# A change to a kernel

A Trainium2 kernel in Tile for eight cores. Each change is traced through the code before it is run; then its result is given, and at the end why.

## The inputs

From the reference program:

~~~python
kernel_name = 'mk_flamingo_gated_d1_seqx_r4_93889f'
~~~

The reference program's inputs, by name, type and shape, before any split over the cores:

~~~text
x: bfloat16 [32, 112, 256]
ctx_512: bfloat16 [32, 375, 128]
g_xattn: bfloat16 [1]
g_ffn: bfloat16 [1]
L0_xattn_Wq: bfloat16 [256, 1024]
L0_xattn_Wk: bfloat16 [128, 1024]
L0_xattn_Wv: bfloat16 [128, 1024]
L0_xattn_Wo: bfloat16 [1024, 256]
L0_xattn_bo: bfloat16 [256]
L0_ffn_router_w: bfloat16 [256, 14]
L0_ffn_rms_w: bfloat16 [14, 256]
L0_ffn_w1: bfloat16 [14, 256, 512]
L0_ffn_w2: bfloat16 [14, 512, 256]
L0_ffn_rms_w_s: bfloat16 [2, 256]
L0_ffn_w1_s: bfloat16 [2, 256, 512]
L0_ffn_w2_s: bfloat16 [2, 512, 256]
~~~

## The kernel

This version passes the check below.

~~~python
import concourse.tile as tile
import concourse.bass as bass
from concourse import mybir
from concourse.masks import make_identity
from concourse.libnrt import PhysicalAddress, logical_to_physical_core_id
from concourse.kernels.custom_comms.operand import get_peer_info
BF = mybir.dt.bfloat16
F32 = mybir.dt.float32
I32 = mybir.dt.int32
AF = mybir.ActivationFunctionType
ALU = mybir.AluOpType
AX = mybir.AxisListType
ET = mybir.EngineType
PSUM = bass.MemoryType.PSUM
NB, NT, D = 4, 112, 256
NTOK = NB * NT
NM, KV = 375, 128
MC = 125
NH, HD = 16, 64
NE, NR, HID = 16, 14, 512
CAP = 128
NBLK = -(-NTOK // CAP)
SL = 2 * NTOK
BLK = 128
NK = SL // BLK
LN_EPS, RMS_EPS, GATE_EPS = 1e-5, 1.1920929e-07, 1e-9
AXES = ("core_a", "core_b", "hbm")
def input_shard_spec():
    return {"x": (AXES, None, None), "ctx_512": (AXES, None, None)}
def kernel(tc, ins, outs):
    nc = tc.nc
    V, A, G, T, SP = nc.vector, nc.scalar, nc.gpsimd, nc.tensor, nc.sync
    out = outs[0]
    with tc.tile_pool(name="const", bufs=1) as cp, tc.tile_pool(name="work", bufs=2) as wp, \
            tc.tile_pool(name="pj", bufs=2, space=PSUM) as pj, \
            tc.manual_schedule(engines={ET.PE, ET.DVE, ET.Activation, ET.Pool}):
        apc = tc.tile_pool(name="att", bufs=1)
        ap = apc.__enter__()
        xt = cp.tile([NT, NB, D], BF, name="xt")
        ct = ap.tile([MC, NB, 3, KV], BF, name="ct")
        wk = ap.tile([128, 1024], BF, name="wk")
        wv = ap.tile([128, 1024], BF, name="wv")
        wq = ap.tile([128, 2, 1024], BF, name="wq")
        gx = cp.tile([128, 2], BF, name="gx")
        bo = cp.tile([128, D], BF, name="bo")
        rtw = cp.tile([128, 2, NR], BF, name="rtw")
        rws = cp.tile([NE, D], BF, name="rws")
        wo = cp.tile([128, 8, D], BF, name="wo")
        w1 = cp.tile([128, NE, 2, HID], BF, name="w1")
        w2 = cp.tile([128, NE, 4, D], BF, name="w2")
        cx = ins["ctx_512"][:, :, :].rearrange("b (p c) d -> p b c d", c=3)
        A.dma_start(out=xt[:], in_=ins["x"][:, :, :].rearrange("b n d -> n b d"))
        SP.dma_start(out=wk[:], in_=ins["L0_xattn_Wk"][:, :])
        A.dma_start(out=ct[:, 0:2], in_=cx[:, 0:2])
        SP.dma_start(out=wv[:], in_=ins["L0_xattn_Wv"][:, :])
        A.dma_start(out=ct[:, 2:4], in_=cx[:, 2:4])
        SP.dma_start(out=wq[:], in_=ins["L0_xattn_Wq"][:, :].rearrange("(k p) f -> p k f", p=128))
        SP.dma_start(out=gx[:, 0:1], in_=ins["g_xattn"][:].rearrange("(a b) -> a b", a=1).to_broadcast([128, 1]))
        SP.dma_start(out=gx[:, 1:2], in_=ins["g_ffn"][:].rearrange("(a b) -> a b", a=1).to_broadcast([128, 1]))
        SP.dma_start(out=bo[:], in_=ins["L0_xattn_bo"][:].rearrange("(a b) -> a b", a=1).to_broadcast([128, D]))
        SP.dma_start(out=rtw[:], in_=ins["L0_ffn_router_w"][:, :].rearrange("(k p) e -> p k e", p=128))
        SP.dma_start(out=rws[0:NR], in_=ins["L0_ffn_rms_w"][:, :])
        SP.dma_start(out=rws[NR:NE], in_=ins["L0_ffn_rms_w_s"][:, :])
        SP.dma_start(out=wo[:], in_=ins["L0_xattn_Wo"][:, :].rearrange("(k p) f -> p k f", p=128))
        for e in [14, 15] + list(range(NR)):
            s1 = ins["L0_ffn_w1"][e] if e < NR else ins["L0_ffn_w1_s"][e - NR]
            s2 = ins["L0_ffn_w2"][e] if e < NR else ins["L0_ffn_w2_s"][e - NR]
            SP.dma_start(out=w1[:, e], in_=s1.rearrange("(k p) f -> p k f", p=128))
            SP.dma_start(out=w2[:, e], in_=s2.rearrange("(k p) f -> p k f", p=128))
        cold = ap.tile([128, 128], BF, name="cold")
        V.memset(cold[:], 0.0)
        ident = cp.tile([128, 128], BF, name="ident")
        make_identity(nc, ident[:])
        A.preload_act_table_set("natural_log_exp_and_others")
        ones = cp.tile([128, 128], BF, name="ones")
        G.memset(ones[:], 1.0)
        mhalf = cp.tile([128, NB], F32, name="mhalf")
        G.memset(mhalf[:], -0.5)
        onef = cp.tile([128, 1], F32, name="onef")
        G.memset(onef[:], 1.0)
        tg = cp.tile([128, 2], F32, name="tg")
        rwf = cp.tile([128, 2, NE], F32, name="rwf")
        load = {"A": 0.0, "V": 0.0}
        def evac(out_, in_, n):
            ca, cv = 0.05 + n * 0.833e-3, 0.07 + n * 1.04e-3
            if load["A"] + ca <= load["V"] + cv:
                load["A"] += ca
                A.copy(out_, in_)
            else:
                load["V"] += cv
                V.tensor_copy(out_, in_)
        xT = ap.tile([128, 2, NTOK], BF, name="xT")
        cT = ap.tile([128, NB * NM], BF, name="cT")
        QT = ap.tile([128, 8, NTOK], BF, name="QT")
        wkT = ap.tile([128, 8, 128], BF, name="wkT")
        QK = ap.tile([128, 2, 8, NTOK], BF, name="QK")
        VT = [ap.tile([MC, 3, NH * HD], BF, name="VT%d" % b) for b in range(NB)]
        xb = cp.tile([NT, NB, D], F32, name="xb")
        x1 = cp.tile([NT, NB, D], F32, name="x1")
        xr = cp.tile([NT, NB, D], BF, name="xr")
        xrT = cp.tile([128, 2, NTOK], BF, name="xrT")
        inv2 = cp.tile([NT, NB], F32, name="inv2")
        oh = cp.tile([NT, NB, 2, NR], BF, name="oh")
        gt = cp.tile([NT, NB, 2, NR], BF, name="gt")
        mask = cp.tile([NT, NB, NR], BF, name="mask")
        gsum = cp.tile([NT, NR], BF, name="gsum")
        gate = cp.tile([NT, NB, 2], F32, name="gate")
        lg = cp.tile([NT, NB, NR], F32, name="lg")
        ex = cp.tile([NT, NB, NR], F32, name="ex")
        m8 = cp.tile([NT, NB, 8], F32, name="m8")
        pos = cp.tile([NT, NB, 2], F32, name="pos")
        off = cp.tile([1, 16], F32, name="off")
        offi = cp.tile([1, 16], I32, name="offi")
        P = cp.tile([NT, NB, SL], BF, name="P")
        PG = cp.tile([NT, NB, SL], BF, name="PG")
        hsh = cp.tile([128, 2, 4, NTOK], BF, name="hsh")
        hs = {e: hsh[:, e - 14] for e in (14, 15)}
        key = cp.tile([1, 2, 32], F32, name="key")
        mvx = cp.tile([NT, NB, 2], F32, name="mvx")
        rsx = cp.tile([NT, NB], F32, name="rsx")
        mv2 = cp.tile([NT, NB, 2], F32, name="mv2")
        big = cp.tile([128, 4 * NT], F32, name="big")
        ok = cp.tile([128, 1], BF, name="ok")
        ci = cp.tile([1, 4], I32, name="ci")
        cw = cp.tile([1, 4], F32, name="cw")
        cf = cp.tile([1, 16], F32, name="cf")
        over = cp.tile([1, NBLK, NR], F32, name="over")
        step = cp.tile([1, NBLK, NR], F32, name="step")
        OT, hj = [None] * NB, []
        def mm(out_, lhsT, rhs, start, stop):
            m = lhsT.shape[-1]
            for r in (slice(0, 64), slice(64, m)):
                T.matmul(out_[r], lhsT[:, r], rhs, start=start, stop=stop, skip_group_check=True)
        def pjt(shape, dt, name):
            return pj.tile(shape, dt, name=name, tag="pj")
        with tc.tile_pool(name="p1", bufs=6, space=PSUM) as p1:
            def p1t(shape, dt, name):
                return p1.tile(shape, dt, name=name, tag="p1")
            def ctx_t(b, eng):
                pt = p1t([128, 3, 128], BF, "ptc")
                for c in range(3):
                    T.transpose(pt[:, c, 0:MC], ct[:, b, c, :], ident[:MC, :MC])
                o = cT[:, b * NM:(b + 1) * NM].rearrange("p (c m) -> p c m", c=3)
                if eng is A:
                    A.copy(o, pt[:, :, 0:MC])
                else:
                    V.tensor_copy(o, pt[:, :, 0:MC])
            def proj_q(j):
                pq = p1t([128, 512], F32, "pq")
                for k in range(2):
                    T.matmul(pq[:, 0:NTOK], wq[:, k, j * 128:(j + 1) * 128], xT[:, k, :], start=(k == 0), stop=(k == 1))
                evac(QT[:, j, :], pq[:, 0:NTOK], NTOK)
            def wk_t(i):
                pt = p1t([128, 4, 128], BF, "ptk")
                for j in range(4):
                    T.transpose(pt[:, j, :], wk[:, (i * 4 + j) * 128:(i * 4 + j + 1) * 128], ident[:])
                evac(wkT[:, i * 4:(i + 1) * 4, :], pt[:], 512)
            def proj_qk(j):
                pq = [p1t([128, 512], F32, "pqk") for o in range(2)]
                for o in range(2):
                    r = slice(o * 64, o * 64 + 64)
                    T.matmul(pq[o][:, 0:NTOK], wkT[r, j, :], QT[r, j, :], start=True, stop=True)
                for o in range(2):
                    evac(QK[:, o, j, :], pq[o][:, 0:NTOK], NTOK)
            def proj_v(b, c, g, p1t=p1t, copy=None):
                pv = p1t([128, 512], F32, "pv")
                (mm if copy else T.matmul)(pv[:MC, :], cT[:, b * NM + c * MC: b * NM + (c + 1) * MC],
                                           wv[:, g * 512:(g + 1) * 512], start=True, stop=True)
                (copy or (lambda o, i: evac(o, i, 512)))(VT[b][:, c, g * 512:(g + 1) * 512], pv[:MC, :])
            def x_t(b, xn):
                pt = p1t([128, 2, NT], BF, "ptx")
                for k in range(2):
                    T.transpose(pt[:, k, :], xn[:, k * 128:(k + 1) * 128], ident[:NT, :NT])
                evac(xT[:, :, b * NT:(b + 1) * NT], pt[:], 2 * NT)
            def warm_up(n):
                pw = p1t([128, 64], F32, "pw")
                for i in range(n):
                    T.matmul(pw[:], cold[:], cold[:, 0:64], start=True, stop=True)
            load["V"] += 0.3
            vs = [(b, c, g) for b in range(NB) for c in range(3) for g in range(2)]
            for b in range(NB):
                st = wp.tile([NT, 6], F32, name="st", bufs=4)
                V.bn_stats(out=st[:], in_=xt[:, b, :])
                V.bn_aggr(out=mvx[:, b, :], in_=st[:])
            G.tensor_scalar_add(rsx[:], mvx[:, :, 1], LN_EPS)
            G.tensor_tensor(rsx[:], rsx[:], mhalf[:NT], op=ALU.pow)
            load["V"] += 2.6
            warm_up(44)
            wk_t(0)
            wk_t(1)
            warm_up(22)
            ctx_t(0, A)
            ctx_t(1, A)
            warm_up(10)
            load["A"] += 0.7
            for v in vs[0:5]:
                proj_v(*v)
            xns = []
            for b in range(NB):
                xn = wp.tile([NT, D], BF, name="xn", bufs=4)
                V.tensor_scalar(xn[:], xt[:, b, :], mvx[:, b, 0:1], rsx[:, b:b + 1], op0=ALU.subtract, op1=ALU.mult)
                xns.append(xn)
            load["V"] += 1.0
            for v in vs[5:9]:
                proj_v(*v)
            for b in range(NB):
                x_t(b, xns[b])
            ctx_t(2, A)
            ctx_t(3, V)
            load["A"] += 0.4
            load["V"] += 0.4
            for v in vs[9:12]:
                proj_v(*v)
            for j in range(8):
                proj_q(j)
                if j:
                    proj_qk(j - 1)
            proj_qk(7)
        euler = cp.tile([NT, NR], F32, name="euler")
        G.memset(euler[:], 2.718281828459045)
        tri = cp.tile([NT, NT], BF, name="tri")
        G.memset(tri[:], 1.0)
        G.affine_select(out=tri[:], in_=tri[:], compare_op=ALU.is_gt, fill=0.0, base=0,
                        pattern=[[1, NT]], channel_multiplier=-1)
        ioti = ap.tile([NT, SL], I32, name="ioti")
        G.iota(ioti[:], pattern=[[1, SL]], base=0, channel_multiplier=0)
        iot = cp.tile([NT, SL], mybir.dt.float16, name="iot")
        G.tensor_copy(iot[:], ioti[:])
        ioe = cp.tile([NT, NR], F32, name="ioe")
        G.tensor_copy(ioe[:], ioti[:, 0:NR])
        G.memset(big[:], 0.0)
        G.memset(cw[:], 0.0)
        G.memset(cf[:], -1e6)
        G.memset(off[:], 0.0)
        G.memset(key[:], -1e6)
        for n in range(NBLK):
            G.memset(step[:, n, :], float(n * CAP))
        A.activation(tg[:], gx[:], AF.Exp, scale=2.0)
        V.tensor_scalar(tg[:], tg[:], 1.0, None, op0=ALU.add)
        V.reciprocal(tg[:], tg[:])
        V.tensor_scalar(tg[:], tg[:], -2.0, 1.0, op0=ALU.mult, op1=ALU.add)
        bog = wp.tile([NT, D], F32, name="bog", bufs=1)
        G.tensor_scalar(bog[:], bo[:NT, :], tg[:NT, 0:1], None, op0=ALU.mult)
        for b in range(NB):
            G.tensor_tensor(xb[:, b, :], bog[:], xt[:, b, :], op=ALU.add)
        py_of = {}
        def out_proj(b, g):
            if g == 0:
                py_of[b] = pjt([128, 512], F32, "py")
            py = py_of[b]
            for j in range(g * 4, g * 4 + 4):
                mm(py[:NT, 0:D], OT[b][:, j, :], wo[:, j, :], start=(j == 0), stop=(j == 7))
            if g == 0:
                return
            V.scalar_tensor_tensor(out=x1[:, b, :], in0=py[:NT, 0:D], scalar=tg[:NT, 0:1], in1=xb[:, b, :],
                                   op0=ALU.mult, op1=ALU.add)
            st = wp.tile([NT, 6], F32, name="st", bufs=4)
            V.bn_stats(out=st[:], in_=x1[:, b, :])
            V.bn_aggr(out=mv2[:, b, :], in_=st[:])
            s = wp.tile([NT, 1], F32, name="s2")
            G.tensor_scalar(s[:], mv2[:, b, 1:2], 1.0 + RMS_EPS, RMS_EPS * LN_EPS, op0=ALU.mult, op1=ALU.add)
            G.tensor_tensor(s[:], s[:], mhalf[:NT, 0:1], op=ALU.pow)
            r = wp.tile([NT, 1], F32, name="r2")
            G.tensor_scalar_add(r[:], mv2[:, b, 1:2], LN_EPS)
            G.tensor_tensor(r[:], r[:], s[:], op=ALU.mult)
            G.tensor_tensor(r[:], r[:], s[:], op=ALU.mult)
            G.tensor_tensor(inv2[:, b:b + 1], r[:], mhalf[:NT, 0:1], op=ALU.pow)
            load["V"] += 0.8
            return s
        def norm2(b, s):
            V.tensor_scalar(xr[:, b, :], x1[:, b, :], mv2[:, b, 0:1], s[:], op0=ALU.subtract, op1=ALU.mult)
            load["V"] += 0.4
        def xr_t(b):
            ptr = pjt([128, 2, NT], BF, "ptr")
            for k in range(2):
                for r in (0, 64):
                    T.transpose(ptr[r:r + 64, k, :], xr[:, b, k * 128 + r:k * 128 + r + 64], ident[:NT, :NT])
            V.tensor_copy(xrT[:, :, b * NT:(b + 1) * NT], ptr[:])
            load["V"] += 0.3
        def choose(lgb, mb, ohb, gtb, maskb):
            ix = wp.tile([NT, 8], mybir.dt.uint32, name="ix")
            ixf = wp.tile([NT, 2], F32, name="ixf")
            V.max_index(out=ix[:], in_max=mb, in_values=lgb)
            V.tensor_copy(ixf[:], ix[:, 0:2])
            i0, i1 = ioe[:].unsqueeze(1).to_broadcast([NT, 2, NR]), ixf[:].unsqueeze(2).to_broadcast([NT, 2, NR])
            V.tensor_tensor(ohb, i0, i1, op=ALU.is_equal)
            V.tensor_tensor(gtb, i0, i1, op=ALU.is_gt)
            V.tensor_tensor(maskb, ohb[:, 0, :], ohb[:, 1, :], op=ALU.add)
        def route(b):
            pl = pjt([NT, NR], F32, "pl")
            for k in range(2):
                mm(pl[:], xrT[:, k, b * NT:(b + 1) * NT], rtw[:, k, :], start=(k == 0), stop=(k == 1))
            V.tensor_copy(lg[:, b, :], pl[:])
            V.max(out=m8[:, b, :], in_=lg[:, b, :])
            choose(lg[:, b, :], m8[:, b, :], oh[:, b], gt[:, b], mask[:, b, :])
            load["V"] += 0.6
        def place():
            with nc.allow_low_precision("small whole numbers"):
                V.tensor_reduce(out=gsum[:], in_=gt[:].rearrange("p b j e -> p e (b j)"), axis=AX.X, op=ALU.add)
            pp = pjt([NT, NB, NR], F32, "pp")
            T.matmul(pp[:], tri[:], mask[:], start=True, stop=False, skip_group_check=True)
            for c in range(NB - 1):
                T.matmul(pp[:, c + 1:, :], ones[:NT, :NT], mask[:, c, :].unsqueeze(1).to_broadcast([NT, NB - 1 - c, NR]),
                         start=False, stop=False, skip_group_check=True)
            T.matmul(pp[:], ones[:NT, :NT], gsum[:].unsqueeze(1).to_broadcast([NT, NB, NR]),
                     start=False, stop=True, skip_group_check=True)
            pm = wp.tile([NT, NB, 2, NR], F32, name="pm", bufs=1)
            V.tensor_tensor(pm[:], oh[:], pp[:].unsqueeze(2).to_broadcast([NT, NB, 2, NR]), op=ALU.mult)
            V.tensor_reduce(out=pos[:], in_=pm[:], axis=AX.X, op=ALU.add)
            return pp
        def offsets(pp):
            V.tensor_scalar(off[:, 0:NR], pp[0:1, 0, :], 0.0, float(SL), op0=ALU.max, op1=ALU.min)
            V.tensor_copy(offi[:, 0:NR], off[:, 0:NR])
        def onehot_a(b, j):
            h = PG[:, b - 2, :]
            A.activation(h, iot[:], AF.Abs, bias=pos[:, b, j:j + 1], scale=-1.0)
            A.activation(h, h, AF.Relu, bias=onef[:NT], scale=-1.0)
            return h
        def onehot(b, out_, gated, half=None):
            if half != 1:
                hj[:] = [wp.tile([NT, SL], BF, name="h%d" % j, bufs=2) for j in range(2)]
            h = hj
            for j in range(2) if half != 1 else ():
                if gated:
                    V.tensor_scalar(h[j][:], iot[:], pos[:, b, j:j + 1], gate[:, b, j:j + 1], op0=ALU.is_equal,
                                    op1=ALU.mult)
                else:
                    V.tensor_scalar(h[j][:], iot[:], pos[:, b, j:j + 1], None, op0=ALU.is_equal)
            if half != 0:
                V.tensor_tensor(out_[:, b, :], h[0][:], h[1][:], op=ALU.add)
            load["V"] += 1.2 if half is None else 0.6
        def gate_exp(b):
            G.tensor_scalar(ex[:, b, :], lg[:, b, :], m8[:, b, 0:1], inv2[:, b:b + 1], op0=ALU.subtract, op1=ALU.mult)
            G.tensor_tensor(ex[:, b, :], euler[:], ex[:, b, :], op=ALU.pow)
        def gates(exb, ohb, gateb, n):
            z = wp.tile([NT, 2, NB], F32, name="z", bufs=1)
            mk = wp.tile([NT, NB, NR], F32, name="mk", bufs=1)
            V.tensor_reduce(out=z[:, 0, 0:n], in_=exb, axis=AX.X, op=ALU.add)
            V.tensor_tensor(mk[:, 0:n], exb, ohb, op=ALU.mult)
            V.tensor_reduce(out=z[:, 1, 0:n], in_=mk[:, 0:n], axis=AX.X, op=ALU.add)
            V.scalar_tensor_tensor(out=z[:, 0, 0:n], in0=z[:, 0, 0:n], scalar=GATE_EPS, in1=z[:, 1, 0:n], op0=ALU.mult,
                                   op1=ALU.add)
            V.tensor_scalar(z[:, 0, 0:n], z[:, 0, 0:n], 1.0, None, op0=ALU.add)
            V.reciprocal(gateb[:, :, 0], z[:, 0, 0:n])
            V.tensor_tensor(gateb[:, :, 1], gateb[:, :, 0], z[:, 1, 0:n], op=ALU.mult)
        def rw_t():
            ptw = pjt([128, 2, NE], BF, "ptw")
            for k in range(2):
                T.transpose(ptw[:, k, :], rws[:, k * 128:(k + 1) * 128], ident[:NE, :NE])
            V.tensor_copy(rwf[:], ptw[:])
        def check_sums():
            t = wp.tile([128, 2], F32, name="ck", bufs=1)
            V.tensor_reduce(out=t[:, 0:1], in_=big[:], axis=AX.X, op=ALU.add)
            V.tensor_reduce(out=t[:NT, 1:2], in_=mv2[:, :, 1], axis=AX.X, op=ALU.add)
            V.scalar_tensor_tensor(out=t[:NT, 0:1], in0=t[:NT, 1:2], scalar=1e-5, in1=t[:NT, 0:1],
                                   op0=ALU.mult, op1=ALU.add)
            V.tensor_scalar(ok[:], t[:, 0:1], 1e25, None, op0=ALU.is_le)
        def check():
            pc = pjt([128, 16], F32, "pc")
            T.matmul(pc[:, 0:1], ones[:], ok[:], start=True, stop=True)
            V.tensor_tensor(cf[:, 0:NR - 1], off[:, 1:NR], off[:, 0:NR - 1], op=ALU.subtract)
            V.tensor_scalar(cf[:, NR - 1:NR], off[:, NR - 1:NR], -1.0, float(SL), op0=ALU.mult, op1=ALU.add)
            V.tensor_scalar(cf[:, 0:NR], cf[:, 0:NR], -float(CAP), None, op0=ALU.add)
            V.tensor_tensor(over[:], cf[:, 0:NR].unsqueeze(1).to_broadcast([1, NBLK, NR]), step[:], op=ALU.is_gt)
            V.tensor_reduce(out=cw[:, 0:1], in_=over[:].rearrange("p a e -> p (a e)"), axis=AX.X, op=ALU.add)
            V.tensor_scalar(cw[:, 1:2], pc[0:1, 0:1], -1.0, 128.0, op0=ALU.mult, op1=ALU.add)
            V.tensor_tensor(cw[:, 2:3], cw[:, 0:1], cw[:, 1:2], op=ALU.add)
            V.tensor_copy(ci[:], cw[:])
        def scale_w1(e, eng=V):
            for k in range(2):
                if eng is A:
                    A.mul(w1[:, e, k, :], w1[:, e, k, :], rwf[:, k, e:e + 1])
                else:
                    eng.tensor_scalar(w1[:, e, k, :], w1[:, e, k, :], rwf[:, k, e:e + 1], None, op0=ALU.mult)
            if eng is V:
                load["V"] += 0.7
        def shared_up(e, b, tag="h"):
            ph = pft(tag, "ph" + tag)
            for j in range(4):
                for k in range(2):
                    T.matmul(ph[:, j * NT:(j + 1) * NT], w1[:, e, k, j * 128:(j + 1) * 128], xrT[:, k, b * NT:(b + 1) * NT],
                             start=(k == 0 and j == 0), stop=(k == 1), skip_group_check=True)
            A.activation(hs[e][:, :, b * NT:(b + 1) * NT], ph[:, 0:4 * NT].rearrange("p (j t) -> p j t", j=4), AF.Silu)
        U = [(b, g, c) for b in range(NB) for g in range(2) for c in range(3)]
        later, late = {}, {}
        def at(i, fn, where=later):
            (where if i < len(U) else later).setdefault(i, []).append(fn)
        with tc.tile_pool(name="pa", bufs=1, space=PSUM, reuse_waits="tile") as pa:
            pt_of, po_of = {}, {}
            def scores(v, defer=False):
                u, o = divmod(v, 2)
                if u >= len(U):
                    return lambda: None
                b, g, c = U[u]
                ps = pa.tile([MC, 4, NT], F32, name="ps", bufs=3)
                mm(ps, cT[:, b * NM + c * MC:b * NM + (c + 1) * MC],
                   QK[:, o, g * 4:(g + 1) * 4, b * NT:(b + 1) * NT], True, True)
                if o == 0:
                    pt_of[u] = wp.tile([MC, 2, 4 * NT], BF, name="pt", bufs=3)
                def exps():
                    A.activation(pt_of[u][:, o, :].rearrange("p (j t) -> p j t", j=4), ps[:], AF.Exp, scale=HD ** -0.5)
                    load["A"] += 0.43
                if defer:
                    return exps
                exps()
            def values(u):
                b, g, c = U[u]
                if c == 0:
                    po_of[b, g] = (pa.tile([128, 4, NT], F32, name="po", bufs=2),
                                   pa.tile([128, 4 * NT], F32, name="pd", bufs=1))
                (po, pd), pt = po_of[b, g], pt_of.pop(u)
                def sums():
                    for o in range(2):
                        r = slice(o * 64, o * 64 + 64)
                        T.matmul(pd[r, :], ones[:MC, 0:64], pt[:, o, :], start=(c == 0), stop=(c == 2),
                                 skip_group_check=True)
                if c:
                    sums()
                for jj in range(4):
                    for o in range(2):
                        h = g * 8 + jj * 2 + o
                        r = slice(o * 64, o * 64 + 64)
                        T.matmul(po[r, jj, :], VT[b][:, c, h * HD:(h + 1) * HD], pt[:, o, jj * NT:(jj + 1) * NT],
                                 start=(c == 0 and jj == 0), stop=(c == 2), skip_group_check=True)
                if c == 0:
                    sums()
            def recip(b, g, between, split):
                if g == 0:
                    OT[b] = wp.tile([128, 8, NT], BF, name="OT")
                rd = wp.tile([128, 4 * NT], F32, name="rd", bufs=3)
                parts = [slice(0, 2 * NT), slice(2 * NT, 4 * NT)] if split else [slice(0, 4 * NT)]
                for r in parts:
                    A.activation(rd[:, r], po_of[b, g][1][:, r], AF.Ln)
                between()
                for i, r in enumerate(parts):
                    A.activation(rd[:, r], rd[:, r], AF.Exp, scale=-1.0)
                    if split:
                        normalise(b, g, rd, (i * 2, i * 2 + 2))
                load["A"] += 0.9
                return rd
            def normalise(b, g, rd, j=(0, 4)):
                V.tensor_tensor(OT[b][:, g * 4 + j[0]:g * 4 + j[1], :], po_of[b, g][0][:, j[0]:j[1], :],
                                rd[:].rearrange("p (j t) -> p j t", j=4)[:, j[0]:j[1], :], op=ALU.mult)
                load["V"] += 0.55
            at(3, rw_t)
            for u, v in zip((0, 1, 2, 3, 4, 5, 6, 8, 9, 11, 14, 15), vs[12:24]):
                at(u, lambda v=v: proj_v(*v, pjt, V.tensor_copy))
            for i, e in enumerate((14, 15)):
                at(5 + i, lambda e=e: scale_w1(e))
            for i, e in enumerate((9, 10, 11, 12, 15, 16, 17, 18, 21, 22)):
                at(e, lambda i=i: scale_w1(i), late)
            box = {}
            for v in range(3):
                scores(v)
            for u, (b, g, c) in enumerate(U):
                for fn in later.pop(u, []):
                    fn()
                scores(2 * u + 3)
                last = scores(2 * u + 4, c == 2)
                values(u)
                for fn in late.pop(u, []):
                    fn()
                if c == 2:
                    rd = recip(b, g, last, u == len(U) - 1)
                    if u < len(U) - 1:
                        at(u + 1, lambda b=b, g=g, rd=rd: normalise(b, g, rd))
                    at(u + 1 + 3 * g, lambda rd=rd: G.tensor_tensor(big[:], big[:], rd[:], op=ALU.add))
                    if g == 1:
                        at(u + 2, lambda b=b: out_proj(b, 0))
                        at(u + 2, lambda b=b: box.update({b: out_proj(b, 1)}), late)
                        at(u + 3, lambda b=b: norm2(b, box[b]), late)
                        at(u + 6 - (b == NB - 1), lambda b=b: xr_t(b))
                        at(u + 8 - (b == NB - 1), lambda b=b: route(b))
                        if b < 2:
                            at(u + 10, lambda b=b: gate_exp(b))
        apc.__exit__(None, None, None)
        with tc.tile_pool(name="pf", bufs=1, space=PSUM, reuse_waits="tile") as pf, \
                tc.tile_pool(name="ffn", bufs=1, reuse_waits="tile") as fp:
            acc = [pf.tile([NT, 2, D], F32, name="acc%d" % i) for i in range(2)]
            def shared_down(b, es=(14, 15)):
                for e in es:
                    for j in range(4):
                        T.matmul(acc[b // 2][:, b % 2, :], hs[e][:, j, b * NT:(b + 1) * NT], w2[:, e, j, :],
                                 start=(e == 14 and j == 0 and b % 2 == 0), stop=False, skip_group_check=True)
            PT = fp.tile([BLK, NK, NTOK], BF, name="PT")
            ysb = fp.tile([BLK, NK, D], BF, name="ysb")
            XT = fp.tile([128, 2, SL + CAP], BF, name="XT")
            yT = fp.tile([128, 2, SL + CAP], BF, name="yT")
            V.memset(XT[:, :, SL:], 0.0)
            hT, pg = {}, {}
            def pft(tag, name):
                return pf.tile([128, 512], F32, name=name, tag=tag, bufs=2)
            def gather(b):
                for i in range(2):
                    for k in range(2):
                        if b == 0:
                            pg[k, i] = pjt([128, 512], F32, "pg") if k else pft("y", "pgy")
                        T.matmul(pg[k, i][:, 0:NTOK], xr[:, b, k * 128:(k + 1) * 128], P[:, b, i * NTOK:(i + 1) * NTOK],
                                 start=(b == 0), stop=(b == NB - 1))
            def gathered():
                for i in range(2):
                    for k in range(2):
                        evac(XT[:, k, i * NTOK:(i + 1) * NTOK], pg[k, i][:, 0:NTOK], NTOK)
            def up(w, o, h):
                ph = pft("h", "ph2")
                for j in range(4):
                    for k in range(2):
                        T.matmul(ph[:, j * CAP:(j + 1) * CAP], w[:, k, j * 128:(j + 1) * 128], XT[:, k, bass.ds(o, CAP)],
                                 start=(k == 0 and j == 0), stop=(k == 1), skip_group_check=True)
                A.activation(h[:], ph[:, 0:4 * CAP].rearrange("p (j c) -> p j c", j=4), AF.Silu)
            def down(w, o, h):
                py = pft("y", "pye")
                for d in range(2):
                    for j in range(4):
                        T.matmul(py[:, d * CAP:(d + 1) * CAP], w[:, j, d * 128:(d + 1) * 128], h[:, j, :],
                                 start=(d == 0 and j == 0), stop=(j == 3), skip_group_check=True)
                V.tensor_copy(yT[:, :, bass.ds(o, CAP)], py[:, 0:2 * CAP].rearrange("p (d c) -> p d c", d=2))
                load["V"] += 0.35
            def pt_t(k):
                pt = pjt([BLK, NTOK], BF, "ptt") if k < 5 else pft("h", "pth")[:].bitcast(BF)[:, 0:NTOK]
                for b in range(NB):
                    T.transpose(pt[:, b * NT:(b + 1) * NT], PG[:, b, k * BLK:(k + 1) * BLK], ident[:NT, :NT])
                evac(PT[:, k, :], pt[:] if k < 5 else pt, NTOK)
            def y_t(k, tag):
                pt = pjt([128, 512], F32, "ptyp") if tag == "p" else pft(tag, "pty" + tag)
                pt = pt[:].bitcast(BF)[:, 0:D]
                for d in range(2):
                    T.transpose(pt[:, d * 128:(d + 1) * 128], yT[:, d, k * BLK:(k + 1) * BLK], ident[:])
                evac(ysb[:, k, :], pt, D)
            left = {}
            for i in sorted(later):
                left[i - len(U)] = later[i]
            def run(i):
                for fn in left.pop(i, []):
                    fn()
            run(0)
            A.preload_act_table_set("silu_and_others")
            shared_up(14, 0)
            shared_up(15, 0)
            shared_up(14, 1, "y")
            shared_up(15, 1, "y")
            run(1)
            shared_down(0)
            shared_up(14, 2)
            shared_up(15, 2)
            run(2)
            gate_exp(2)
            run(3)
            shared_down(1, (14,))
            run(4)
            shared_down(1, (15,))
            run(6)
            gate_exp(3)
            shared_up(14, 3)
            shared_up(15, 3)
            for e in range(10, NR):
                scale_w1(e, G)
            shared_down(2, (14,))
            pp = place()
            assert not left, left.keys()
            onehot(0, P, False)
            offsets(pp)
            for b in range(1, NB):
                if b < 2:
                    onehot(b, P, False)
                else:
                    h = [onehot_a(b, 0), PG[:, b, :]]
                    V.tensor_scalar(h[1], iot[:], pos[:, b, 1:2], None, op0=ALU.is_equal)
                    V.tensor_tensor(P[:, b, :], h[0], h[1], op=ALU.add)
            shared_down(2, (15,))
            shared_down(3)
            gather(0)
            _, offs = nc.values_load_multi_w_load_instructions(
                offi[0:1, 0:NR], engines=[ET.PE, ET.DVE], min_val=0, max_val=SL,
                skip_runtime_bounds_check_because="clamped to 0 .. SL by offsets()")
            gather(1)
            gather(2)
            gather(3)
            load["A"] = load["V"] = 0.0
            gathered()
            for e in range(NR):
                hT[e] = wp.tile([128, 4, CAP], BF, name="hT", bufs=3)
                up(w1[:, e], offs[e], hT[e])
                load["A"] += 0.48
                if e:
                    down(w2[:, e - 1], offs[e - 1], hT[e - 1])
                if e == 0:
                    gates(ex[:], oh[:, :, 1, :], gate, NB)
                if 1 <= e <= 8:
                    onehot((e - 1) // 2, PG, True, (e - 1) % 2)
                if e == 9:
                    check_sums()
                    load["A"] = load["V"] = 0.0
                if e == 11:
                    check()
                if e >= 10:
                    pt_t(e - 10)
            down(w2[:, NR - 1], offs[NR - 1], hT[NR - 1])
            for k in range(4, NK):
                pt_t(k)
            for k in range(NK):
                y_t(k, "ypyhpyh"[k])
            def at1(t, i):
                return t[:, bass.ds(i, 1)].rearrange("p a d -> p (a d)")
            def at2(t, i):
                return t[:, bass.ds(i, 1)].rearrange("p a j d -> p (a j d)")
            def more(sp):
                mx8 = sp.tile([1, 8], F32, name="mx8")
                ix8 = sp.tile([1, 8], mybir.dt.uint32, name="ix8")
                ixf = sp.tile([1, 4], F32, name="ixf1")
                oh1 = sp.tile([1, 2, 32], F32, name="oh1")
                ei = sp.tile([1, 2], I32, name="ei")
                V.max(out=mx8[:], in_=key[:, 0, :])
                V.max_index(out=ix8[:], in_max=mx8[:], in_values=key[:, 0, :])
                V.tensor_copy(ixf[:, 0:1], ix8[:, 0:1])
                V.tensor_scalar(oh1[:, 0], iot[0:1, 0:32], ixf[:, 0:1], None, op0=ALU.is_equal)
                V.tensor_tensor(oh1[:, 1], key[:, 1], oh1[:, 0], op=ALU.mult)
                V.tensor_reduce(out=ixf[:, 1:2], in_=oh1[:, 1], axis=AX.X, op=ALU.add)
                V.tensor_copy(ei[:, 1:2], ixf[:, 1:2])
                V.tensor_scalar(ixf[:, 2:3], ixf[:, 0:1], 16.0, -16.0, op0=ALU.is_ge, op1=ALU.mult)
                V.tensor_tensor(ixf[:, 2:3], ixf[:, 2:3], ixf[:, 0:1], op=ALU.add)
                V.tensor_copy(ei[:, 0:1], ixf[:, 2:3])
                V.tensor_scalar(oh1[:, 1], oh1[:, 0], -float(CAP), None, op0=ALU.mult)
                V.tensor_tensor(key[:, 1], key[:, 1], oh1[:, 1], op=ALU.add)
                V.tensor_scalar(oh1[:, 1, 0:16], oh1[:, 1, 0:16], 1e6, None, op0=ALU.mult)
                V.tensor_tensor(key[:, 0], key[:, 0], oh1[:, 1], op=ALU.add)
                e = nc.values_load(ei[0:1, 0:1], min_val=0, max_val=NR - 1)
                o = nc.values_load(ei[0:1, 1:2], min_val=0, max_val=SL)
                w1e = sp.tile([128, 2, HID], BF, name="w1e")
                w2e = sp.tile([128, 4, D], BF, name="w2e")
                SP.dma_start(out=w1e[:], in_=w1[:, bass.ds(e, 1)].rearrange("p a k f -> p (a k) f"))
                SP.dma_start(out=w2e[:], in_=w2[:, bass.ds(e, 1)].rearrange("p a k f -> p (a k) f"))
                h2 = sp.tile([128, 4, CAP], BF, name="h2")
                up(w1e, o, h2)
                down(w2e, o, h2)
            def keys():
                V.tensor_copy(key[:, 0, 16:], cf[:])
                V.tensor_tensor(key[:, 1, 16:], cf[:], off[:], op=ALU.add)
            def redo_batch(sp, b, wks, wvs, wqs, zero):
                cs = sp.tile([MC, 3, KV], BF, name="cs")
                SP.dma_start(out=cs[:], in_=cx[:, bass.ds(b, 1)].rearrange("p a c d -> p (a c) d"))
                cTs = sp.tile([128, NM], BF, name="cTs")
                xs = sp.tile([NT, D], BF, name="xs")
                xTs = sp.tile([128, 2, NT], BF, name="xTs")
                st1 = sp.tile([NT, 4], F32, name="st1")
                pc = pjt([128, 3, 128], BF, "pcs")
                for c in range(3):
                    T.transpose(pc[:, c, 0:MC], cs[:, c, :], ident[:MC, :MC])
                V.tensor_copy(cTs[:].rearrange("p (c m) -> p c m", c=3), pc[:, :, 0:MC])
                V.tensor_copy(st1[:, 0:2], at1(mvx, b))
                V.tensor_copy(st1[:, 2:3], rsx[:, bass.ds(b, 1)])
                V.tensor_scalar(xs[:], at1(xt, b), st1[:, 0:1], st1[:, 2:3], op0=ALU.subtract, op1=ALU.mult)
                px = pjt([128, 2, NT], BF, "pxs")
                for k in range(2):
                    T.transpose(px[:, k, :], xs[:, k * 128:(k + 1) * 128], ident[:NT, :NT])
                V.tensor_copy(xTs[:], px[:])
                py = acc[0][:, 0, :]
                T.matmul(py, zero[:, 0:NT], zero[:, 0:D], start=True, stop=False, skip_group_check=True)
                with tc.For_i(0, 8) as j:
                    wj = sp.tile([128, 5, D], BF, name="wj")
                    V.tensor_copy(wj[:, 0, 0:128], wks[:, bass.ds(j * 128, 128)])
                    for k in range(2):
                        V.tensor_copy(wj[:, 1 + k, 0:128], wqs[:, k, bass.ds(j * 128, 128)])
                    V.tensor_copy(wj[:, 3, 0:128], wvs[:, bass.ds(j * 128, 128)])
                    Vj = sp.tile([MC, 3, 128], BF, name="Vj")
                    pv = pjt([MC, 3, 128], F32, "pvs")
                    for c in range(3):
                        T.matmul(pv[:, c, :], cTs[:, c * MC:(c + 1) * MC], wj[:, 3, 0:128], start=(c == 0), stop=(c == 2),
                                 skip_group_check=True)
                    V.tensor_copy(Vj[:], pv[:])
                    Kj = sp.tile([128, NM], BF, name="Kj")
                    Qj = sp.tile([128, NT], BF, name="Qj")
                    pk = pft("h", "pks")
                    T.matmul(pk[:, 0:NM], wj[:, 0, 0:128], cTs[:], start=True, stop=True)
                    V.tensor_copy(Kj[:], pk[:, 0:NM])
                    pq = pft("y", "pqs")
                    for k in range(2):
                        T.matmul(pq[:, 0:NT], wj[:, 1 + k, 0:128], xTs[:, k, :], start=(k == 0), stop=(k == 1))
                    V.tensor_copy(Qj[:], pq[:, 0:NT])
                    ob = sp.tile([NT, 2, HD], BF, name="obj")
                    for o in range(2):
                        r = slice(o * 64, o * 64 + 64)
                        ps = pft("h", "pss")
                        T.matmul(ps[:NT, 0:NM], Qj[r, :], Kj[r, :], start=True, stop=True)
                        mx = sp.tile([NT, 2], F32, name="mx")
                        V.tensor_reduce(out=mx[:, 0:1], in_=ps[:NT, 0:NM], axis=AX.X, op=ALU.max)
                        V.tensor_scalar(mx[:, 0:1], mx[:, 0:1], -(HD ** -0.5), None, op0=ALU.mult)
                        pr = sp.tile([NT, NM], BF, name="pr")
                        A.activation(pr[:], ps[:NT, 0:NM], AF.Exp, bias=mx[:, 0:1], scale=HD ** -0.5,
                                     accum_out=mx[:, 1:2])
                        pt = pjt([128, 3, 128], BF, "pts")
                        for c in range(3):
                            T.transpose(pt[:MC, c, 0:NT], pr[:, c * MC:(c + 1) * MC], ident[:NT, :NT])
                        prT = sp.tile([MC, 3, NT], BF, name="prT")
                        V.tensor_copy(prT[:], pt[:MC, :, 0:NT])
                        po = pft("y", "pos")
                        for c in range(3):
                            T.matmul(po[:NT, 0:HD], prT[:, c, :], Vj[:, c, r], start=(c == 0), stop=(c == 2))
                        V.reciprocal(mx[:, 1:2], mx[:, 1:2])
                        V.tensor_scalar(ob[:, o, :], po[:NT, 0:HD], mx[:, 1:2], None, op0=ALU.mult)
                    V.tensor_copy(wj[:, 4, :], at1(wo, j))
                    pt = pjt([128, NT], BF, "pto")
                    T.transpose(pt[:], ob[:].rearrange("p a d -> p (a d)"), ident[:NT, :NT])
                    oj = sp.tile([128, NT], BF, name="oj")
                    V.tensor_copy(oj[:], pt[:])
                    T.matmul(py, oj[:], wj[:, 4, :], start=False, stop=False, skip_group_check=True)
                x1b = sp.tile([NT, D], F32, name="x1b")
                V.scalar_tensor_tensor(out=x1b[:], in0=py, scalar=tg[:NT, 0:1], in1=at1(xb, b),
                                       op0=ALU.mult, op1=ALU.add)
                V.tensor_copy(at1(x1, b), x1b[:])
                st = sp.tile([NT, 6], F32, name="st6")
                V.bn_stats(out=st[:], in_=x1b[:])
                V.bn_aggr(out=st1[:, 0:2], in_=st[:])
                rr = sp.tile([NT, 3], F32, name="rr")
                G.tensor_scalar(rr[:, 0:1], st1[:, 1:2], 1.0 + RMS_EPS, RMS_EPS * LN_EPS, op0=ALU.mult, op1=ALU.add)
                G.tensor_tensor(rr[:, 0:1], rr[:, 0:1], mhalf[:NT, 0:1], op=ALU.pow)
                G.tensor_scalar_add(rr[:, 1:2], st1[:, 1:2], LN_EPS)
                G.tensor_tensor(rr[:, 1:2], rr[:, 1:2], rr[:, 0:1], op=ALU.mult)
                G.tensor_tensor(rr[:, 1:2], rr[:, 1:2], rr[:, 0:1], op=ALU.mult)
                G.tensor_tensor(rr[:, 1:2], rr[:, 1:2], mhalf[:NT, 0:1], op=ALU.pow)
                xrb = sp.tile([NT, D], BF, name="xrb")
                V.tensor_scalar(xrb[:], x1b[:], st1[:, 0:1], rr[:, 0:1], op0=ALU.subtract, op1=ALU.mult)
                V.tensor_copy(at1(xr, b), xrb[:])
                ptr = pjt([128, 2, NT], BF, "ptr2")
                for k in range(2):
                    T.transpose(ptr[:, k, :], xrb[:, k * 128:(k + 1) * 128], ident[:NT, :NT])
                V.tensor_copy(xTs[:], ptr[:])
                V.tensor_copy(xrT[:, :, bass.ds(b * NT, NT)], ptr[:])
                pl = pjt([NT, NR], F32, "pl2")
                for k in range(2):
                    T.matmul(pl[:], xTs[:, k, :], rtw[:, k, :], start=(k == 0), stop=(k == 1))
                lgb = sp.tile([NT, 2, NR], F32, name="lgb")
                mxb = sp.tile([NT, 8], F32, name="mxb")
                V.tensor_copy(lgb[:, 0, :], pl[:])
                V.max(out=mxb[:], in_=lgb[:, 0, :])
                ohb = sp.tile([NT, 2, 2, NR], BF, name="ohb")
                mkb = sp.tile([NT, NR], BF, name="mkb")
                choose(lgb[:, 0, :], mxb[:], ohb[:, 0], ohb[:, 1], mkb[:])
                V.tensor_copy(at2(oh, b), ohb[:, 0].rearrange("p j e -> p (j e)"))
                V.tensor_copy(at2(gt, b), ohb[:, 1].rearrange("p j e -> p (j e)"))
                V.tensor_copy(at1(mask, b), mkb[:])
                V.tensor_scalar(lgb[:, 0, :], lgb[:, 0, :], mxb[:, 0:1], rr[:, 1:2], op0=ALU.subtract, op1=ALU.mult)
                A.activation(lgb[:, 1, :], lgb[:, 0, :], AF.Exp)
                V.tensor_copy(at1(ex, b), lgb[:, 1, :])
            def redo(sp):
                wks = sp.tile([128, 1024], BF, name="wks")
                wvs = sp.tile([128, 1024], BF, name="wvs")
                wqs = sp.tile([128, 2, 1024], BF, name="wqs")
                SP.dma_start(out=wks[:], in_=ins["L0_xattn_Wk"][:, :])
                SP.dma_start(out=wvs[:], in_=ins["L0_xattn_Wv"][:, :])
                SP.dma_start(out=wqs[:], in_=ins["L0_xattn_Wq"][:, :].rearrange("(k p) f -> p k f", p=128))
                zero = sp.tile([128, 512], BF, name="zero")
                V.memset(zero[:], 0.0)
                with tc.For_i(0, NB) as b:
                    redo_batch(sp, b, wks, wvs, wqs, zero)
                with tc.For_i(0, 4) as j:
                    for e in (14, 15):
                        wj = sp.tile([128, 2, 128], BF, name="wj1")
                        V.tensor_copy(wj[:], w1[:, e, :, bass.ds(j * 128, 128)])
                        ph = pft("h", "phr")
                        for k in range(2):
                            T.matmul(ph[:, 0:NTOK], wj[:, k, :], xrT[:, k, :], start=(k == 0), stop=(k == 1))
                        A.activation(at1(hs[e], j), ph[:, 0:NTOK], AF.Silu)
                for i in range(2):
                    T.matmul(acc[i][:].rearrange("p a d -> p (a d)"), zero[:, 0:NT], zero[:], start=True, stop=False,
                             skip_group_check=True)
                hq = sp.tile([128, 2, 4, NT], BF, name="hq")
                w2q = sp.tile([128, 4, D], BF, name="w2q")
                with tc.For_i(0, 2) as e:
                    V.tensor_copy(w2q[:], w2[:, bass.ds(e + 14, 1)].rearrange("p a k f -> p (a k) f"))
                    with tc.For_i(0, 2) as q:
                        for i in range(2):
                            V.tensor_copy(hq[:, i], hsh[:, bass.ds(e, 1), :, bass.ds(q * NT + 2 * i * NT, NT)].rearrange(
                                "p a j t -> p (a j) t"))
                            for k in range(4):
                                T.matmul(acc[i][:, bass.ds(q, 1), :].rearrange("p a d -> p (a d)"), hq[:, i, k, :],
                                         w2q[:, k, :], start=False, stop=False, skip_group_check=True)
                offsets(place())
                gates(ex[:], oh[:, :, 1, :], gate, NB)
                for b in range(NB):
                    onehot(b, P, False)
                for k in range(2):
                    for i in range(2):
                        pg[k, i] = pjt([128, 512], F32, "pg") if k else pft("y", "pgy")
                        T.matmul(pg[k, i][:], zero[:, 0:128], zero[:], start=True, stop=False, skip_group_check=True)
                with tc.For_i(0, NB) as b:
                    Pb = sp.tile([NT, SL], BF, name="Pb")
                    xrb = sp.tile([NT, D], BF, name="xrc")
                    V.tensor_copy(Pb[:], at1(P, b))
                    V.tensor_copy(xrb[:], at1(xr, b))
                    for k in range(2):
                        for i in range(2):
                            T.matmul(pg[k, i][:, 0:NTOK], xrb[:, k * 128:(k + 1) * 128], Pb[:, i * NTOK:(i + 1) * NTOK],
                                     start=False, stop=False, skip_group_check=True)
                gathered()
                for b in range(NB):
                    onehot(b, PG, True)
                with tc.For_i(0, NK) as k:
                    pgk = sp.tile([NT, NB, BLK], BF, name="pgk")
                    V.tensor_copy(pgk[:], PG[:, :, bass.ds(k * BLK, BLK)])
                    pt = pjt([BLK, NTOK], BF, "ptt")
                    for b in range(NB):
                        T.transpose(pt[:, b * NT:(b + 1) * NT], pgk[:, b, :], ident[:NT, :NT])
                    V.tensor_copy(at1(PT, k), pt[:])
                check()
                V.tensor_scalar(key[:, 0, 0:NR], ioe[0:1, :], -1e3, 1e6, op0=ALU.mult, op1=ALU.add)
                V.tensor_copy(key[:, 1, 0:NR], off[:, 0:NR])
                V.tensor_scalar(cw[:, 0:1], cw[:, 0:1], float(NR), None, op0=ALU.add)
                V.tensor_copy(ci[:], cw[:])
            r = nc.values_load(ci[0:1, 2:3], min_val=0, max_val=1 << 12)
            with tc.If(r > 0):
                with tc.tile_pool(name="slow", bufs=1) as sp:
                    r = nc.values_load(ci[0:1, 1:2], min_val=0, max_val=128)
                    with tc.If(r > 0):
                        redo(sp)
                    keys()
                    r = nc.values_load(ci[0:1, 0:1], min_val=0, max_val=NR * NBLK)
                    with tc.For_i(0, r):
                        more(sp)
                    with tc.For_i(0, NK) as k:
                        yk = sp.tile([128, 2, BLK], BF, name="yk")
                        V.tensor_copy(yk[:], yT[:, :, bass.ds(k * BLK, BLK)])
                        pt = pjt([128, 512], F32, "ptyp")[:].bitcast(BF)[:, 0:D]
                        for d in range(2):
                            T.transpose(pt[:, d * 128:(d + 1) * 128], yk[:, d, :], ident[:])
                        V.tensor_copy(at1(ysb, k), pt)
            ob2 = [fp.tile([NT, D], BF, name="ob2%d" % b) for b in range(NB)]
            every = [fp.tile([NT, 8, D], BF, name="every%d" % b) for b in range(NB)]
            with tc.collective(replica_groups=[list(range(8))], shared_outs=[t[:] for t in every], sems=NB) as cc:
                for b in (0, 2, 1, 3):
                    for k in range(NK):
                        T.matmul(acc[b // 2][:, b % 2, :], PT[:, k, b * NT:(b + 1) * NT], ysb[:, k, :],
                                 start=False, stop=(k == NK - 1), skip_group_check=True)
                    V.scalar_tensor_tensor(out=ob2[b][:], in0=acc[b // 2][:, b % 2, :], scalar=tg[:NT, 1:2],
                                           in1=x1[:, b, :], op0=ALU.mult, op1=ALU.add)
                for arm in tc.SwitchCoreId(engines=[ET.Pool, ET.SP], n=512):
                    rank = arm.logical % 8
                    chip = [PhysicalAddress.from_phys(logical_to_physical_core_id(arm.logical - rank + r, arm.node_id_4),
                                                      node_id=arm.node_id_4) for r in range(8)]
                    to = get_peer_info(arm.pa, chip[0])
                    for b in (0, 2, 1, 3):
                        cc.remote_dma(every[b][:, rank, :], ob2[b][:], remote_sem=cc.sems[b], pid=to.peer_pid,
                                      routing_id=to.peer_routing_id, dma_engine_mask=to.peer_dma_mask)
                    if rank == 0:
                        for b in (0, 2, 1, 3):
                            n = sum(bin(get_peer_info(c, chip[0]).peer_dma_mask).count("1") for c in chip)
                            cc.wait_inc(cc.sems[b], n, acquire=[every[b][:]])
                            SP.dma_start(out=out[:, :, :].rearrange("(r b) n d -> b n r d", b=NB)[b], in_=every[b][:])
~~~

## The check

Each version is built for the chip and then run in the instruction-level simulator with its race detector on. The run must end, and the outputs must be finite and agree with the reference within bounds. A version can fail by a data race, a semaphore race, a deadlock, NaN or inf, wrong values, a read of memory that it has not written, or a refusal by the build. The simulator fills memory that was never written with NaN and refuses most reads of bytes that still belong to an earlier tile. Tile gives a tile its slot at its first write; tiles of one tag take their slots in the order in which the code first writes them, while other ready work may be reordered; a deadlock over slots is found when the kernel is built.

## Change 1, to the kernel above

~~~diff
--- before.py
+++ after.py
@@ -18,7 +18,7 @@
 MC = 125
 NH, HD = 16, 64
 NE, NR, HID = 16, 14, 512
-CAP = 128
+CAP = 48
 NBLK = -(-NTOK // CAP)
 SL = 2 * NTOK
 BLK = 128
~~~

### Trace

1. The single hunk sets `CAP` from 128 to 48. It alters:
   - `NBLK = -(-NTOK // CAP)`, from 4 to 10, so `over` and `step` become [1,10,14].
   - `XT` and `yT`, from [128,2,1024] to [128,2,944].
   - `hT` (tag hT, 3 bufs) and `h2`, to [128,4,48].
   - The PSUM columns used in `ph2` (tag h) and `pye` (tag y).
   - The constants in `check()` and `more()`, and the `more` loop bound.

2. Legality of `up`. `ph[:, j * CAP:(j + 1) * CAP]` covers columns 0..47, 48..95, 96..143 and 144..191 of a 512-column fp32 bank. The start flag is set only at k=0, j=0. It clears the bits of the whole bank, so j=1..3 overwrite at k=0 and add at k=1. The activation reads `ph[:, 0:4 * CAP]`, which is 192 columns, all written. `down` fills 96 columns in the same way. Shapes agree, and one bank holds each output.

3. Space. `over` and `step` grow from 224 to 560 bytes each, +672 in total. `hT` shrinks by 640 bytes times three, and `XT` and `yT` by 320 bytes each. The net is a decrease, so there is no space refusal.

4. Does `XT` stay in bounds and initialised? `offs[e]` lies in 0..896 and the window is 48 wide, so the last column is at most 943, inside 944. `gathered()` writes 0..447 and 448..895, and `V.memset(XT[:, :, SL:], 0.0)` writes 896..943. Every column `up` can read has a writer.

5. Does the overflow arithmetic hold? `step[:, n, :]` gets 0, 48, ..., 432, and `cf` is count − 48. For a count of 64, `cf` is 16 and only 16 > 0 is true, giving one extra block. For a count of 448, `cf` is 400, which exceeds 0..384 (nine values), and 48 + 9·48 = 480 covers it. `more` starts at off + count − 48 and steps back by 48. With 400 left, the ninth window starts at off + 400 − 384 = off + 16, above the expert's own start. The loop bound of 140 exceeds any sum. The slow path's logic adapts to 48.

6. Who writes `yT` before the main path reads it? The only writer there is `V.tensor_copy(yT[:, :, bass.ds(o, CAP)], ...)` in `down`, called once per expert. First trip: e=0 writes columns off[0]..off[0]+47. Middle: e=7 writes off[7]..off[7]+47. Last: e=13 writes off[13]..off[13]+47. At most 14·48 = 672 distinct columns are written. No memset of `yT` is printed; the memset names `XT` only.

7. Which columns are read? `for k in range(NK): y_t(k, ...)` transposes `yT[:, d, k * BLK:(k + 1) * BLK]` for k=0..6, that is columns 0..895 for both d. Each of the 448 tokens marks two experts, so the 14 counts sum to 896, a mean of 64. Thus at least 896 − 672 = 224 columns have no write, whatever the routing. With `CAP` at 128, contiguous windows covered all 896 as long as no count exceeded 128.

8. Does a line close the hole before the read? `more(sp)` would fill the gaps and the later loop rewrites `ysb`, but both stand inside `tc.If(r > 0)`, after the seven `y_t` calls. These calls are unconditional, so the bad read comes first even though its result would be replaced.

9. What do those bytes hold? `yT` belongs to pool `ffn`, opened after `apc.__exit__`. The `att` pool held about 68 KB per partition (`VT` alone 24,576 bytes, `QK` 14,336). `ffn` needs about 35 KB, so its likely place is that freed range. The gaps would then still hold attention tiles' data; otherwise they are unwritten NaN. Either way the transpose reads bytes its tile never received.

10. Remaining places: `values_load` bounds cover r ≤ 140, and `1 << 12` covers `ci[2]`. No wait or semaphore is removed, and no engine order changes.

11. Weighing: the uncovered `yT` columns are certain by count on every schedule and come before the slow path that would repair them. The forecast is a refused read of never-written or earlier-tile bytes at `y_t`. NaN on the way is the next possibility. A pass would need the stale bytes to be tolerated until `ysb` is rewritten.

Verdict before the run: it reads memory that it has not written, or goes out of bounds (chance of passing: 9 in 100).

### Result

The version produced NaN or inf.

~~~text
concourse.bass_interp.WorkerFailure: Worker process crashed during simulation: 3 (exit code 1), 4 (exit code 1), 8 (exit code 1)
Worker 3 raised bass_rust.NonfiniteError: ptyh_1943 has 512 nan elements, 1.5625%
(The other workers' errors are in this exception's `raised`, and on stderr.)
~~~

## Trying a fix

Steps 6 to 8 found this. `ptyh_1943` is a tag h tile of `y_t`. Its bf16 view has 128·256 = 32768 elements; 512, or 1.5625%, are NaN: four unwritten gap columns of `yT` over 128 partitions, likely unwritten padding between attention tiles. All gaps need defined values before `y_t`.

~~~diff
--- before.py
+++ after.py
@@ -488,4 +488,5 @@
             yT = fp.tile([128, 2, SL + CAP], BF, name="yT")
             V.memset(XT[:, :, SL:], 0.0)
+            V.memset(yT[:, :, 0:SL], 0.0)
             hT, pg = {}, {}
             def pft(tag, name):
~~~

Columns 0..895, all that `y_t` reads, become finite before any `down`; `more` later replaces the zeros and the loop rewrites `ysb`. No space is added. The memset makes VectorE wait for attention's last reads of those bytes, but everything those reads need was issued earlier, so no cycle arises. The risk left is the slow path, now taken by every core with a count above 48: its windows were recounted and cover each expert. Chance of passing: 85 in 100.

The patched version passed the check.

The pass confirms that defined values in columns 0..895 of `yT` satisfy the check with `CAP = 48`; the patched version was not run on a chip. The memset only quiets the check: with a mean count of 64 the slow path always rewrites `ysb`. It adds one VectorE instruction. The message alone does not settle the "four unwritten gap columns": two columns, each in both halves d, give the same total. A count from the code does fit four. If `ffn` starts where `att` did and the tiles lie in code order, padded to 32 bytes, the 8 bytes of padding after `cT` fall on columns 396..399 of `yT` at d=1, in block 3. That placement is inferred.

## Why change 1 failed

The rule comes from the code: a `yT` column is defined only if a `down` window covers it before `y_t` reads it. Windows start at `offs[e]`, so any expert with more than 48 assignments leaves a gap ahead of the next expert's window.

With `CAP = 128`, the windows covered everything as long as no count exceeded 128.

On a chip, only the checker objects: the transposes would carry stale bytes into `ysb` rows that this branch overwrites (not run).

The trace in hindsight. Steps 6 to 8 decided it, and they recount correctly, as do the slow path's nine windows for a count of 448 in step 5 and the 0..943 bound in step 4.

The cause was reached, but step 11's forecast of "a refused read" did not come true: the message is a NonfiniteError. Step 9 rested on a guess about pool placement and left open stale data or NaN; the result shows NaN in at least two columns. The message does not name the block; the inferred placement above gives block 3. What the other gap columns held is not shown. The patched version's pass bears out that the slow path works with 48.

To carry over. When a window or capacity constant shrinks, add up the columns the windows write and compare them with every column read unconditionally. A fallback that fills the rest later does not define them for an earlier read.
